# A change to a kernel

A Trainium2 kernel in raw Bass. Each change is traced through the code before it is run; then its result is given, and at the end why.

## The inputs

The reference program's inputs, by name, type and shape:

~~~text
x: float32 [6250, 32]
src: int32 [200000]
dst: int32 [200000]
edge_attr_3: float32 [200000, 3]
edge_attr_32: float32 [200000, 32]
L0_gnn_W: float32 [512, 32]
L0_gnn_b: float32 [32]
L1_gnn_w: float32 [4, 32, 32]
L1_gnn_fc_w: float32 [1, 64]
L1_gnn_fc_b: float32 [1]
L1_gnn_bias: float32 [32]
L2_gnn_W1a: float32 [32, 128]
L2_gnn_b1a: float32 [128]
L2_gnn_W2a: float32 [128, 32]
L2_gnn_b2a: float32 [32]
L2_gnn_W1b: float32 [32, 128]
L2_gnn_b1b: float32 [128]
L2_gnn_W2b: float32 [128, 32]
L2_gnn_b2b: float32 [32]
L3_gnn_lin0_w: float32 [32, 32]
L3_gnn_lin0_b: float32 [32]
L3_gnn_en1_w: float32 [128, 32]
L3_gnn_en1_b: float32 [128]
L3_gnn_en2_w: float32 [1024, 128]
L3_gnn_en2_b: float32 [1024]
L3_gnn_conv_bias: float32 [32]
L3_gnn_gru_wih: float32 [96, 32]
L3_gnn_gru_whh: float32 [96, 32]
L3_gnn_gru_bih: float32 [96]
L3_gnn_gru_bhh: float32 [96]
~~~

## The kernel

This version passes the check below. Parts that the changes do not touch are left out, as marked.

~~~python
import concourse.bass as bass
from concourse import mybir
from contextlib import ExitStack
F32 = mybir.dt.float32
I32 = mybir.dt.int32
ALU = mybir.AluOpType
ACT = mybir.ActivationFunctionType
AXX = mybir.AxisListType.X
P = 128
D = 32
ROW = 40
W_SRC, W_DST, W_SLO, W_DLO, W_A3, W_A32 = 0, 1, 2, 3, 4, 7
NY = 16
HEADS = 4
EH = 128
STEPS = 6
U = 4
Q = 4
class Kit:
    pass
class Steps:
    def __init__(self, engine, sem, base=0):
        self.engine, self.sem, self.base, self.n = engine, sem, base, 0
    def __call__(self, instruction):
        self.n += 1
        instruction.then_inc(self.sem, 1)
        self.engine.wait_ge(self.sem, self.base + self.n)
    def turn(self, i, each):
        return Steps(self.engine, self.sem, self.base + self.n + i * each)
# ... lines 30 to 34 left out
    k.NB = (k.N + P - 1) // P
    k.NP = k.NB * P
    k.LASTN = k.N - (k.NB - 1) * P
    k.G = 7
# ... lines 39 to 45 left out
    k.TURNS = k.NT // body
    k.BC = (k.NT + P - 1) // P
    return k
def semaphores(k, ctx, prefix=""):
# ... lines 50 to 56 left out
def spread(vector, parts=P):
    return vector.rearrange("(a f) -> a f", a=1).to_broadcast([parts, vector.shape[0]])
def column(vector):
    return vector.rearrange("(p a) -> p a", a=1)
def zero_psum(k, flat, banks, done):
    for b in range(banks):
        last = k.nc.tensor.matmul(flat[:, b * 512:(b + 1) * 512], k.zeros[:, 0:P], k.zeros[:, :],
                                  start=True, stop=True)
    last.then_inc(done, 1)
def layernorm_relu(k, step, x, h, big, small, squares_summed, scaled):
# ... lines 67 to 70 left out
    step(v.tensor_tensor(h[:, :, :], x[:, :, :], small[:, 0, :].unsqueeze(2).to_broadcast(wide), ALU.subtract))
    step(v.tensor_tensor(big[:, :, :], h[:, :, :], h[:, :, :], ALU.mult))
    step(v.tensor_reduce(small[:, 1, :], big[:, :, :], AXX, ALU.add))
    v.tensor_scalar(small[:, 1, :], small[:, 1, :], 1.0 / D, 1e-5, ALU.mult, ALU.add).then_inc(squares_summed, 1)
    step.engine.wait_ge(scaled, 1)
    step(v.reciprocal(small[:, 1, :], small[:, 1, :]))
    step(v.tensor_tensor(h[:, :, :], h[:, :, :], small[:, 1, :].unsqueeze(2).to_broadcast(wide), ALU.mult))
# ... lines 78 to 81 left out
def load_and_prepare(k, a):
    nc = k.nc
    with ExitStack() as ctx:
        sb = lambda n, s, d=F32: ctx.enter_context(nc.sbuf_tensor(n, s, d))
        sem = semaphores(k, ctx)
        en1_rows = sb("en1_rows", [EH, D])
        en2_rows = sb("en2_rows", [P, D * D // P, EH])
# ... lines 89 to 98 left out
        tp = ctx.enter_context(nc.psum_tensor("prep_tp", [P, 4, 512], F32))
# ... lines 100 to 105 left out
        def _(sp):
            def load(out, in_):
                sp.dma_start(out, in_).then_inc(loaded, 16)
                n_loads[0] += 1
            load(en1_rows[:, :], a["L3_gnn_en1_w"])
            load(en2_rows[:, :, :], rows_of(a["L3_gnn_en2_w"]))
            load(gru_rows[:, 0, :], a["L3_gnn_gru_wih"])
            load(gru_rows[:, 1, :], a["L3_gnn_gru_whh"])
            load(lin_rows[:, :], a["L3_gnn_lin0_w"])
            load(w0_rows[:, :, :], a["L0_gnn_W"].rearrange("(i j) o -> i j o", i=D))
            load(gru_b[:, 0, :], spread(a["L3_gnn_gru_bih"]))
            load(gru_b[:, 1, :], spread(a["L3_gnn_gru_bhh"]))
            load(fc[:, :], a["L1_gnn_fc_w"].to_broadcast([D, 2 * D]))
            load(w1_rows[:, :, :], a["L1_gnn_w"].rearrange("h f o -> f h o"))
            load(k.b0[:, :], spread(a["L0_gnn_b"]))
            load(k.w1[:, :], a["L1_gnn_w"].rearrange("h f o -> (h f) o"))
            load(k.fcb[:, :], spread(a["L1_gnn_fc_b"]))
            load(k.b1[:, :], spread(a["L1_gnn_bias"]))
            for n, s in enumerate("ab"):
                load(k.w2in[:, n, :], a[f"L2_gnn_W1{s}"])
                load(k.b2in[:, n:n + 1], column(a[f"L2_gnn_b1{s}"]))
                load(k.w2out[:, n, :], a[f"L2_gnn_W2{s}"])
# ... lines 128 to 134 stand in the diff
            load(k.X[0:k.LASTN, k.NB - 1, :], a["x"][(k.NB - 1) * P:k.N, :])
        @block.scalar
        def _(act):
            layernorm_root(k, act, small, squares_summed, scaled)
# ... lines 139 to 146 left out
        def _(pool):
# ... lines 148 to 150 left out
            step(nc.gpsimd.memset(k.zeros[:, :], 0.0))
            step = Steps(pool, consts)
            step(nc.gpsimd.iota(k.iota[:, :], [[1, P]], base=0, channel_multiplier=0,
                                allow_small_or_imprecise_dtypes=True))
            step(nc.gpsimd.memset(k.ident[:, :], 0.0))
            step(nc.gpsimd.memset(k.ones[:, :], 1.0))
            step(nc.gpsimd.affine_select(out=k.ident[:, :], in_=k.ident[:, :], compare_op=ALU.not_equal,
                                         fill=1.0, base=0, pattern=[[-1, P]], channel_multiplier=1))
            step(nc.gpsimd.affine_select(out=k.below[:, :], in_=k.ones[:, :], compare_op=ALU.is_gt,
                                         fill=0.0, base=0, pattern=[[1, P]], channel_multiplier=-1))
        @block.tensor
        def _(pe):
# ... lines 163 to 165 left out
            for c in range(8):
                flip(tp[:, c // 4, c % 4 * P:c % 4 * P + P], en2_rows[:, c, :], k.ident[:, :])
            flip(tp[0:D, 2, 0:EH], en1_rows[:, :], k.ident[:, :])
            for s in range(2):
                flip(tp[0:D, 2, P + s * 96:P + s * 96 + 96], gru_rows[:, s, :], k.ident[0:96, 0:96])
            flip(tp[0:D, 3, 0:D], lin_rows[:, :], k.ident[0:D, 0:D]).then_inc(turned, 1)
        @block.vector
        def _(dve):
# ... lines 174 to 176 left out
            v.memset(k.rgru[:, :], 0.0).then_inc(x_cleared, 1)
            dve.wait_ge(loaded, 16 * n_loads[0])
            step(v.tensor_copy(k.w0[:, :].rearrange("i (o j) -> i j o", j=NY), w0_rows[:, :, :]))
            for s in range(2):
                step(v.tensor_tensor(w1_fc[:, :, :], w1_rows[:, :, :],
                                     fc[:, s * D:s * D + D].unsqueeze(1).to_broadcast([D, HEADS, D]), ALU.mult))
                step(v.tensor_reduce(k.wa[:, s * HEADS:(s + 1) * HEADS], w1_fc[:, :, :], AXX, ALU.add))
            step(v.tensor_tensor(k.gate_b[:, 0:2 * D], gru_b[:, 0, 0:2 * D], gru_b[:, 1, 0:2 * D], ALU.add))
            step(v.tensor_copy(k.gate_b[:, 2 * D:4 * D].rearrange("p (s f) -> p s f", s=2), gru_b[:, :, 2 * D:3 * D]))
# ... lines 186 to 192 stand in the diff
            step(v.tensor_copy(k.rgru[D:2 * D, 3 * D:4 * D], tp[0:D, 2, P + 96 + 2 * D:P + 192]))
            step(v.tensor_copy(k.lin[:, :], tp[0:D, 3, 0:D]))
def place_edges(k, a):
    nc = k.nc
    T1 = k.TC + 1
    with ExitStack() as ctx:
        sb = lambda n, s, d=F32: ctx.enter_context(nc.sbuf_tensor(n, s, d))
        sem = semaphores(k, ctx)
# ... lines 201 to 209 left out
        last = sb("last", [P, 2, k.NB])
# ... lines 211 to 215 left out
        sums = ctx.enter_context(nc.psum_tensor("count_sums", [P, 2, 2, P], F32))
        loaded, cleared, counted, summed = sem("keys_in"), sem("keys_cleared"), sem("counted"), sem("summed")
# ... lines 218 to 220 left out
        def _(sp):
            sp.wait_ge(cleared, 1)
# ... lines 223 to 232 left out
        def _(pool):
            step = Steps(pool, numbered)
            step(nc.gpsimd.iota(tile_no[:, :], [[P, k.BC]], base=0, channel_multiplier=1,
                                allow_small_or_imprecise_dtypes=True))
        @block.tensor
        def _(pe):
            pe.wait_ge(counted, 1)
            for s in range(2):
                nc.tensor.matmul(sums[:, s, 0, 0:k.NB], k.ones[:, :], count[:, s, :], start=True, stop=True)
                done = nc.tensor.matmul(sums[:, s, 1, 0:k.NB], k.below[:, :], count[:, s, :], start=True, stop=True)
            done.then_inc(summed, 1)
        @block.vector
        def _(dve):
# ... lines 246 to 248 left out
            v.memset(keys[:, :, k.TC:T1], k.NB * P).then_inc(cleared, 1)
# ... lines 250 to 298 left out
def sort_edges(k, a):
# ... lines 300 to 303 left out
    with ExitStack() as ctx:
        sb = lambda n, s, d=F32: ctx.enter_context(nc.sbuf_tensor(n, s, d))
        sem = semaphores(k, ctx)
# ... lines 307 to 311 left out
        packed, free, put, cleared = sem("packed"), sem("rows_free"), sem("placed"), sem("rows_cleared")
# ... lines 313 to 318 left out
        def _(sp):
            sp.dma_start(attr3[:, 0:k.TC, :], a["edge_attr_3"][0:k.TC * P, :].rearrange("(p t) f -> p t f", p=P)).then_inc(loaded, 16)
            sp.dma_start(attr3[0:k.REM, k.TC, :], a["edge_attr_3"][k.TC * P:k.E, :]).then_inc(loaded, 16)
            sp.wait_ge(cleared, 2)
# ... lines 323 to 330 left out
        def _(dve):
            v = nc.vector
            for h in range(2):
                v.memset(rows[h][:, :, :], 0.0).then_inc(cleared, 1)
            dve.wait_ge(cleared, 2)
# ... lines 336 to 371 left out
def read_sorted(k):
    nc = k.nc
    C = k.NT // Q // Q
    with ExitStack() as ctx:
        sb = lambda n, s, d=F32: ctx.enter_context(nc.sbuf_tensor(n, s, d))
        sem = semaphores(k, ctx)
# ... lines 378 to 385 left out
        used, steps, made, stored = sem("sorted_used"), sem("read_steps"), sem("harm_made"), sem("harm_stored")
# ... lines 387 to 398 left out
        def _(act):
            with act.Fori(0, n // 2) as i:
                for h in range(2):
                    act.wait_ge(squared, 2 * i + h + 1)
                    nc.scalar.activation(t[:, :, 0], t[:, :, 0], ACT.Sqrt).then_inc(rooted, 1)
                    act.wait_ge(made, 2 * i + h + 1)
# ... lines 405 to 408 left out
        def _(dve):
# ... lines 410 to 414 left out
            with dve.Fori(0, n // 2) as i:
                for h in range(2):
# ... lines 417 to 463 left out
                    last.then_inc(made, 1)
                    dve.wait_ge(made, c + 1)
                    assert step.n == K
def project_nodes(k, name, src, rhs, width, sinks, sink, finish=None, store=None):
    nc, G = k.nc, k.G
    with ExitStack() as ctx:
        sb = lambda n, s, d=F32: ctx.enter_context(nc.sbuf_tensor(f"{name}_{n}", s, d))
        pb = lambda n, s: ctx.enter_context(nc.psum_tensor(f"{name}_{n}", s, F32))
        sem = semaphores(k, ctx, f"{name}_")
# ... lines 473 to 497 left out
        def _(act):
            act.sem_inc(multiplied, 1)
            with act.Fori(0, k.NG) as g:
                act.wait_ge(turned, g + 2)
                act.wait_ge(multiplied, g + 1)
                nc.scalar.activation(flat[:, :], turned_ps[:, 0:G * P], ACT.Copy).then_inc(flattened, 1)
# ... lines 504 to 525 left out
def harmonic_table(k):
    nc, G = k.nc, k.G
    with ExitStack() as ctx:
        sb = lambda n, s, d=F32: ctx.enter_context(nc.sbuf_tensor(n, s, d))
        sem = semaphores(k, ctx)
# ... lines 531 to 557 left out
        def _(act):
            with act.Fori(0, k.NG) as g:
                act.wait_ge(turned, g + 2)
                act.wait_ge(taken, g * G + 6)
                nc.scalar.activation(flat[:, :], turned_ps[:, 0:G * P], ACT.Copy).then_inc(flattened, 1)
# ... lines 563 to 577 left out
def gather(k, pool, s, c, q, free, copied, started, index, table, into, landed, before=0):
# ... lines 579 to 583 left out
    for u in range(U):
        g.indirect_dma_start(into[q][:, u, :], None, table,
                             bass.IndirectOffsetOnAxis(ap=index[q][:, u:u + 1], axis=0)).then_inc(landed[q], 16)
def one_hot_away(k, s, c, hot, near):
    for u in range(U):
        last = k.nc.scalar.activation(hot[:, u, :], k.iota[:, :], ACT.Abs, bias=k.neglo[s][:, bass.ds(c * U + u, 1)])
    last.then_inc(near, 1)
# ... lines 591 to 595 left out
def harmonic_layer(k):
    nc, s = k.nc, 1
    with ExitStack() as ctx:
        sb = lambda n, sh, d=F32: ctx.enter_context(nc.sbuf_tensor(n, sh, d))
        pb = lambda n, sh: ctx.enter_context(nc.psum_tensor(n, sh, F32))
        sem = semaphores(k, ctx)
        index = [sb(f"h_index{q}", [P, U], I32) for q in range(Q)]
        got = [sb(f"h_got{q}", [P, U, NY * D]) for q in range(Q)]
        harm = [sb(f"h_harm{q}", [P, U, NY]) for q in range(Q)]
        attr = [sb(f"h_attr{q}", [P, U, D]) for q in range(Q)]
        hot = [sb(f"h_hot{q}", [P, U, P]) for q in range(Q)]
        msg = [sb(f"h_msg{q}", [P, U, D]) for q in range(Q)]
# ... lines 608 to 611 left out
        sums = pb("h_sums", [P, 2048])
        turned_ps = [pb(f"h_turned_ps{h}", [D, U * P]) for h in range(2)]
        hidden_ps = [pb(f"h_hidden_ps{h}", [P, U * P]) for h in range(2)]
        free, copied, started = sem("h_free"), sem("h_copied"), sem("h_started")
        landed, base = k.landed, k.landed_base
        loaded = [sem(f"h_loaded{q}") for q in range(Q)]
        stored = [sem(f"h_stored{q}") for q in range(Q)]
        near, made, flipped, flat = sem("h_near"), sem("h_made"), sem("h_flipped"), sem("h_flat")
        hidden_done, hidden_made, multiplied, msg_made = sem("h_hid_done"), sem("h_hid_made"), sem("h_multiplied"), sem("h_msg_made")
# ... lines 621 to 637 left out
        def _(act):
            for q in range(Q):
                act.sem_inc(stored[q], 16)
            with act.Fori(0, k.TURNS) as i:
                for q in range(Q):
# ... lines 643 to 646 left out
                    nc.scalar.activation(turned[q % 2][:, :], turned_ps[q % 2][:, :], ACT.Copy).then_inc(flat, 1)
                    act.wait_ge(near, c + 1)
                    one_hot_of(k, hot[q]).then_inc(made, 1)
# ... lines 650 to 658 left out
        def _(pe):
            pe.sem_inc(free, Q)
            zero_psum(k, sums, 4, steps)
            with pe.Fori(0, k.TURNS) as i:
                for q in range(Q):
# ... lines 664 to 671 left out
                    pe.wait_ge(made, c + 1)
                    pe.wait_ge(msg_made, c + 3)
# ... lines 674 to 678 left out
        def _(dve):
            v = nc.vector
            dve.sem_inc(msg_made, 2)
            with dve.Fori(0, k.TURNS) as i:
                for q in range(Q):
                    c = i * Q + q
                    dve.wait_ge(msg_made, c + 1)
                    dve.wait_ge(landed[q], i * (16 * U) + (base + 16 * U))
# ... lines 687 to 693 left out
                    v.tensor_reduce(msg[q][:, :, :].rearrange("p u o -> p (u o)"),
                                    product[q % 2][:, :, :].rearrange("p u (o j) -> p (u o) j", j=NY), AXX, ALU.add).then_inc(msg_made, 1)
# ... lines 696 to 701 left out
def attention_tables(k):
    nc = k.nc
    with ExitStack() as ctx:
        sb = lambda n, s, d=F32: ctx.enter_context(nc.sbuf_tensor(n, s, d))
        sem = semaphores(k, ctx)
# ... lines 707 to 711 left out
        steps, ready, turned, reduced, spread_s, stored = (sem(f"at_{n}") for n in ("steps", "ready", "turned", "reduced", "spread", "stored"))
# ... lines 713 to 715 left out
        def _(dve):
# ... lines 717 to 721 left out
            v.tensor_reduce(least[:, 0:1], moved[:, :, :].rearrange("p b h -> p (b h)"), AXX, ALU.min).then_inc(ready, 1)
            dve.wait_ge(turned, 1)
            v.tensor_reduce(row[:, 0:1], ps[0:1, 0:P], AXX, ALU.min).then_inc(reduced, 1)
# ... lines 725 to 730 left out
        def _(pe):
            pe.wait_ge(ready, 1)
            nc.tensor.transpose(ps[0:1, 0:P], least[:, 0:1], k.ident[:, :]).then_inc(turned, 1)
# ... lines 734 to 741 left out
def attention_maxima(k):
    nc, s = k.nc, 0
    with ExitStack() as ctx:
        sb = lambda n, sh, d=F32: ctx.enter_context(nc.sbuf_tensor(n, sh, d))
        sem = semaphores(k, ctx)
        index = [sb(f"m_index{q}", [P, U], I32) for q in range(Q)]
        got = [sb(f"m_got{q}", [P, U, HEADS]) for q in range(Q)]
        hot = [sb(f"m_hot{q}", [P, U, P]) for q in range(Q)]
# ... lines 750 to 752 left out
        free, copied, started = sem("m_free"), sem("m_copied"), sem("m_started")
        landed, base = k.landed, k.landed_base
        near, made, diag_made, spread_s, taken, kept = (sem(f"m_{n}") for n in ("near", "made", "diag_made", "spread", "taken", "kept"))
# ... lines 756 to 762 left out
        def _(act):
            with act.Fori(0, k.TURNS) as i:
                for q in range(Q):
# ... lines 766 to 768 left out
                    act.wait_ge(near, c + 1)
                    one_hot_of(k, hot[q]).then_inc(made, 1)
        @block.tensor
        def _(pe):
            pe.sem_inc(free, Q)
            with pe.Fori(0, k.TURNS) as i:
                for q in range(Q):
                    c = i * Q + q
                    pe.wait_ge(made, c + 1)
# ... lines 778 to 784 left out
        def _(dve):
            v = nc.vector
            def keep(i, q):
                c, half = i * Q + q, q % 2
                dve.wait_ge(free, c + 1 + Q)
                v.tensor_reduce(best[half][:, :], spread_ps[half][:, :, :].rearrange("p u (h e) -> p (u h) e", h=HEADS),
                                AXX, ALU.max).then_inc(taken, 1)
# ... lines 792 to 797 left out
            def turn(i, first=False):
                for q in range(Q):
                    dve.wait_ge(landed[q], i * (16 * U) + (base + 16 * U))
                    wide = [P, U * HEADS, P]
                    v.tensor_tensor(diag[q % 2][:, :, :, :].rearrange("p u h e -> p (u h) e"),
                                    k.ident[:, :].unsqueeze(1).to_broadcast(wide),
                                    got[q][:, :, :].rearrange("p u h -> p (u h)").unsqueeze(2).to_broadcast(wide),
                                    ALU.mult).then_inc(diag_made, 1)
# ... lines 806 to 829 left out
def attention_layer(k):
    nc, s, W = k.nc, 0, HEADS * D + HEADS
    with ExitStack() as ctx:
        sb = lambda n, sh, d=F32: ctx.enter_context(nc.sbuf_tensor(n, sh, d))
        pb = lambda n, sh: ctx.enter_context(nc.psum_tensor(n, sh, F32))
        sem = semaphores(k, ctx)
        index = [sb(f"a_index{q}", [P, U], I32) for q in range(Q)]
        got = [sb(f"a_got{q}", [P, U, D + HEADS]) for q in range(Q)]
        hot = [sb(f"a_hot{q}", [P, U, P]) for q in range(Q)]
        cold = [sb(f"a_cold{h}", [P, U, P]) for h in range(2)]
        score = sb("a_score", [P, 2, U, HEADS])
        load = [sb(f"a_load{q}", [P, U, W]) for q in range(Q)]
        turned_ps = [pb(f"a_turned_ps{h}", [P, U * P]) for h in range(2)]
        own_ps = [pb(f"a_own_ps{h}", [P, 512]) for h in range(2)]
        sums = [pb(f"a_sums{h}", [P, U, 256]) for h in range(2)]
        free, copied, started = sem("a_free"), sem("a_copied"), sem("a_started")
        landed, base = k.landed, k.landed_base
        near, made, turned, flat, owned, steps, summed = (
            sem(f"a_{n}") for n in ("near", "made", "turned", "flat", "owned", "steps", "summed"))
        scored, powered, loaded, added = (sem(f"a_{n}") for n in ("scored", "powered", "loaded", "added"))
# ... lines 850 to 857 left out
        def _(act):
            def power(i, q):
                act.wait_ge(scored, i * Q + (q + 1))
                nc.scalar.activation(load[q % Q][:, :, HEADS * D:W], score[:, q % 2, :, :], ACT.Exp).then_inc(powered, 1)
            def turn(i, first=False):
                for q in range(Q):
# ... lines 864 to 866 left out
                    act.wait_ge(near, c + 1)
                    one_hot_of(k, hot[q]).then_inc(made, 1)
                    act.wait_ge(turned, c + 1)
                    nc.scalar.activation(cold[q % 2][:, :, :].rearrange("p u e -> p (u e)"), turned_ps[q % 2][:, :], ACT.Copy).then_inc(flat, 1)
# ... lines 871 to 877 left out
        def _(pe):
# ... lines 879 to 884 left out
            def turn(i, first=False):
                for q in range(Q):
                    c = i * Q + q
                    pe.wait_ge(made, c + 1)
# ... lines 889 to 906 left out
        def _(dve):
            v = nc.vector
            def rate(i, q):
                c = i * Q + q
                step = Steps(dve, steps, c * K)
                dve.wait_ge(landed[q], i * (16 * U) + (base + 16 * U))
# ... lines 913 to 952 left out
def attention_output(k):
    nc, G = k.nc, k.G
    with ExitStack() as ctx:
        sb = lambda n, s, d=F32: ctx.enter_context(nc.sbuf_tensor(n, s, d))
        sem = semaphores(k, ctx)
# ... lines 958 to 999 left out
        def _(act):
            with act.Fori(0, k.NG) as g:
                act.wait_ge(turned, g + 1)
                nc.scalar.activation(flat[:, :], turned_ps[:, 0:G * P], ACT.Copy).then_inc(flattened, 1)
            layernorm_root(k, act, small, squares_summed, scaled)
def node_networks(k):
    nc, G = k.nc, k.G
    half = G * P // 2
    with ExitStack() as ctx:
        sb = lambda n, s, d=F32: ctx.enter_context(nc.sbuf_tensor(n, s, d))
        sem = semaphores(k, ctx)
# ... lines 1011 to 1047 left out
        def _(act):
            with act.Fori(0, k.NG) as g:
                act.wait_ge(turned, g + 2)
                nc.scalar.activation(flat[:, :], turned_ps[:, 0:G * P], ACT.Copy).then_inc(flattened, 1)
# ... lines 1052 to 1057 left out
        def _(dve):
            with dve.Fori(0, k.NG) as g:
                dve.wait_ge(second_done, g + 1)
                for n, to in enumerate((k.first, second)):
                    nc.vector.tensor_tensor(to[:, bass.ds(g * G, G), :], outer_ps[:, n, 0:G * D].rearrange("p (j f) -> p j f", f=D),
                                            k.b2out[:, n, :].unsqueeze(1).to_broadcast([P, G, D]), ALU.add).then_inc(steps, 1)
# ... lines 1064 to 1068 left out
def gating_layer(k):
    nc, W = k.nc, 2 * D
    HALF = U // 2
    with ExitStack() as ctx:
        sb = lambda n, sh, d=F32: ctx.enter_context(nc.sbuf_tensor(n, sh, d))
        pb = lambda n, sh: ctx.enter_context(nc.psum_tensor(n, sh, F32))
        sem = semaphores(k, ctx)
        index = [sb(f"g_index{q}", [P, U], I32) for q in range(Q)]
        got = [sb(f"g_got{q}", [P, U, D]) for q in range(Q)]
        attr = [sb(f"g_attr{q}", [P, U, D]) for q in range(Q)]
        hot = [sb(f"g_hot{q}", [P, U, P]) for q in range(Q)]
        load = [sb(f"g_load{q}", [P, U, W]) for q in range(Q)]
        hidden = [sb(f"g_hidden{q}", [EH, HALF * P]) for q in range(Q)]
        weight = [sb(f"g_weight{q}", [P, HALF, D * D]) for q in range(Q)]
# ... lines 1083 to 1085 left out
        sums = [pb(f"g_sums{h}", [P, 512]) for h in range(2)]
        weight_ps = [pb(f"g_weight_ps{h}", [P, D * D]) for h in range(2)]
        free, copied, started = sem("g_free"), sem("g_copied"), sem("g_started")
        landed, base = k.landed, k.landed_base
# ... lines 1090 to 1092 left out
        near, made, squashed, gated_s, steps = (sem(f"g_{n}") for n in ("near", "made", "squashed", "gated_s", "steps"))
        summed, added, weighed, biased = (sem(f"g_{n}") for n in ("summed", "added", "weighed", "biased"))
        norms = [(sem(f"squares_summed{n}"), sem(f"scaled{n}")) for n in (3, 4)]
        chunks = k.TURNS * Q
        block = ctx.enter_context(nc.Block())
        @block.sync
        def _(sp):
            def put(s, i, q):
                sp.wait_ge(biased, (i * Q + q) * HALF + (s * chunks + 2) * HALF)
                sp.dma_start(k.weight_dram[q][:, bass.ds(i * (U * D * D) + s * (HALF * D * D), HALF * D * D)],
                             weight[q][:, :, :].rearrange("p u w -> p (u w)")).then_inc(stored[q], 16)
            for s in range(2):
                rows = k.edges[s].rearrange("(p t) w -> p t w", p=P)
                first = s * chunks
# ... lines 1107 to 1124 left out
        def _(pool):
            for s in range(2):
                with pool.Fori(0, k.TURNS) as i:
                    for q in range(Q):
                        gather(k, pool, s, i * Q + q, q, free, copied, started, index, k.second_table, got, landed, s * chunks)
        @block.scalar
        def _(act):
            for s in range(2):
                with act.Fori(0, k.TURNS) as i:
                    for q in range(Q):
                        c = i * Q + q
                        act.wait_ge(free, c + (s * chunks + 1))
                        one_hot_away(k, s, c, hot[q], near)
                        act.wait_ge(loaded[q], i * 16 + (s * k.TURNS + 1) * 16)
                        nc.scalar.activation(load[q][:, :, 0:D], attr[q][:, :, :], ACT.Sigmoid).then_inc(squashed, 1)
                        act.wait_ge(near, c + (s * chunks + 1))
                        one_hot_of(k, hot[q]).then_inc(made, 1)
# ... lines 1142 to 1144 left out
        def _(pe):
            pe.sem_inc(free, Q)
            for s in range(2):
                first = s * chunks
                with pe.Fori(0, k.TURNS) as i:
                    for q in range(Q):
                        c = i * Q + q
                        pe.wait_ge(fetched[q], i * 16 + (s * k.TURNS + 1) * 16)
                        for u in range(HALF):
# ... lines 1154 to 1160 stand in the diff
                        pe.wait_ge(added, c + (first + 1))
                        for u in range(U):
                            last = nc.tensor.matmul(sums[q % 2][:, u * W:(u + 1) * W], hot[q][:, u, :], load[q][:, u, :],
                                                    start=True, stop=True)
                        last.then_inc(free, 1)
        @block.vector
        def _(dve):
            v = nc.vector
            def add(s, i, q):
                c = i * Q + q
                step = Steps(dve, summed, (c + s * chunks) * U + 1)
                at = blocks_of(k, dve, s, c)
                dve.wait_ge(free, c + (s * chunks + 1 + Q))
                for u in range(U):
                    to = total[:, bass.ds(at[u], 1), :].rearrange("p a w -> p (a w)")
                    step(v.tensor_tensor(to, to, sums[q % 2][:, u * W:(u + 1) * W], ALU.add))
                dve.sem_inc(added, 1)
            dve.sem_inc(biased, HALF)
# ... lines 1179 to 1183 left out
            for s in range(2):
                def turn(i, opening=False):
                    for q in range(Q):
                        c = i * Q + q
# ... lines 1188 to 1194 stand in the diff
                        if q >= 1:
                            add(s, i, q - 1)
                        elif not opening:
                            add(s, i - 1, Q - 1)
# ... lines 1199 to 1205 left out
            step(v.tensor_tensor(quotient[:, :, :], quotient[:, :, :], total[:, :, D:W], ALU.mult))
# ... lines 1207 to 1212 left out
def edge_conditioned_layer(k, out):
    nc, s, G = k.nc, 1, k.G
    chunks = k.TURNS * Q
    W = 2 * D
    WIDE = D * D
    FOLD = 256
    V = U - 1
    with ExitStack() as ctx:
        sb = lambda n, sh, d=F32: ctx.enter_context(nc.sbuf_tensor(n, sh, d))
        sem = semaphores(k, ctx)
        index = [sb(f"e_index{h}", [P, 2 * U], I32) for h in range(2)]
        got = [sb(f"e_got{q}", [P, U, D]) for q in range(Q)]
        weight = [sb(f"e_weight{q}", [P, U, WIDE]) for q in range(Q)]
        hot = [sb(f"e_hot{q}", [P, U, P]) for q in range(Q)]
        msg = [sb(f"e_msg{q}", [P, U, D]) for q in range(Q)]
        both, both_flat = sb("e_both", [P, G, W]), sb("e_both_flat", [W, G * P])
        gates, fresh = sb("e_gates", [P, G, 4 * D]), sb("e_fresh", [P, G, D])
        node_ps = [ctx.enter_context(nc.psum_tensor(f"e_node{h}", [P, 1024], F32)) for h in range(2)]
        sums = ctx.enter_context(nc.psum_tensor("e_sums", [P, 2048], F32))
# ... lines 1232 to 1245 stand in the diff
        def _(sp):
            with sp.Fori(0, STEPS) as r:
                with sp.Fori(0, k.TURNS) as i:
                    for q in range(Q):
                        c = i * Q + q
                        sp.wait_ge(reached, r * chunks + c + 1)
                        sp.wait_ge(msg_made, r * chunks + c + 1)
                        sp.dma_start(weight[q][:, :, :].rearrange("p u w -> p (u w)"),
                                     k.weight_dram[q][:, bass.ds(i * (U * WIDE), U * WIDE)]).then_inc(loaded[q], 16)
            sp.wait_ge(cleared, 1)
# ... lines 1256 to 1259 left out
        def _(pool):
            g_ = nc.gpsimd
            def fill(h, t):
                g_.tensor_copy(index[h][:, :], k.other[s][:, bass.ds(t, 2 * U)]).then_inc(copied, 1)
            def turn(r, i, opening=False):
# ... lines 1265 to 1271 stand in the diff
                        at = q % 2 * U + u
                        g_.indirect_dma_start(got[q][:, u, :], None, k.round_table,
# ... lines 1274 to 1280 stand in the diff
                        pool.sem_inc(passed, 1)
                        fill(1, i * (Q * U) + 2 * U)
                    if q == 2:
                        for other in (0, 1):
                            pool.wait_ge(landed[other], done + 16 * U)
# ... lines 1286 to 1292 stand in the diff
                turn(r, 0, opening=True)
                with pool.Fori(1, k.TURNS) as i:
                    turn(r, i)
                pool.wait_ge(copied, (r + 1) * (2 * k.TURNS + 1))
        @block.scalar
# ... lines 1298 to 1303 stand in the diff
                        c = i * Q + q
                        act.wait_ge(free, r * chunks + c + 1)
# ... lines 1306 to 1311 stand in the diff
                    a_.activation(both_flat[:, :], node_ps[0][0:W, 0:G * P], ACT.Copy).then_inc(r_flat, 1)
                    act.wait_ge(r_gated, n + 1)
                    a_.activation(gates[:, :, 0:2 * D], gates[:, :, 0:2 * D], ACT.Sigmoid).then_inc(r_squashed, 1)
                    act.wait_ge(r_fresh, n + 1)
                    a_.activation(fresh[:, :, :], fresh[:, :, :], ACT.Tanh).then_inc(r_tanh, 1)
                act.wait_ge(r_steps, (r + 1) * (k.NG * RK) + 1)
                act.dma_start(rows_of(k.round_table), k.H[:, :, :]).then_inc(t_stored, 16)
        @block.tensor
        def _(pe):
            t_ = nc.tensor
            def gather_up(r, i, q):
                n = r * chunks + i * Q + q
                pe.wait_ge(made, n + 1)
                for u in range(V):
                    if u == 0:
# ... lines 1327 to 1333 stand in the diff
                last.then_inc(reached, 1)
            def add_up(r, i, q):
                n = r * chunks + i * Q + q
                at = blocks_of(k, pe, s, i * Q + q)
                pe.wait_ge(folded, n + 3)
                pe.wait_ge(msg_made, n + (Q + 1))
                for u in range(U):
                    last = t_.matmul(sums[:, bass.ds(at[u] * D, D)], k.ident[:, :] if u < V else hot[q][:, u, :], msg[q][:, u, :],
                                     start=False, stop=True, skip_group_check=True)
                last.then_inc(free, 1)
            def turn(r, i, opening=False):
# ... lines 1345 to 1348 left out
                    elif not opening:
                        add_up(r, i - 1, Q - 1)
            pe.sem_inc(free, Q)
# ... lines 1352 to 1358 stand in the diff
                add_up(r, k.TURNS - 1, Q - 1)
                with pe.Fori(0, k.NG) as g:
                    n = r * k.NG + g
                    pe.wait_ge(r_ready, n + 1)
                    pe.sem_inc(passed, 1)
                    for j in range(G):
                        last = t_.transpose(node_ps[0][0:W, j * P:(j + 1) * P], both[:, j, :], k.ident[:, :])
                    last.then_inc(r_turned, 1)
                    pe.wait_ge(r_flat, n + 1)
                    for j in range(G):
                        last = t_.matmul(node_ps[1][:, j * P:(j + 1) * P], both_flat[:, j * P:(j + 1) * P], k.rgru[:, :], start=True, stop=True)
                    last.then_inc(r_done, 1)
        @block.vector
        def _(dve):
# ... lines 1373 to 1379 stand in the diff
                dve.wait_ge(reached, n + (Q + 1))
                v.tensor_reduce(msg[q][:, 0:V, :], node_ps[q % 2][:, 0:V * FOLD].rearrange("p (u i o) -> p u o i", u=V, o=D),
                                AXX, ALU.add).then_inc(folded, 1)
            def turn(r, i, opening=False):
# ... lines 1384 to 1399 stand in the diff
            dve.sem_inc(folded, 2)
            with dve.Fori(0, STEPS) as r:
                turn(r, 0, opening=True)
                with dve.Fori(1, k.TURNS) as i:
                    turn(r, i)
                fold(r, k.TURNS - 1, Q - 1)
                dve.wait_ge(free, (r + 1) * chunks + Q)
                dve.sem_inc(passed, 1)
                with dve.Fori(0, k.NG) as g:
# ... lines 1409 to 1412 left out
                    z = both[:, :, 0:D]
                    total = sums[:, bass.ds(g * (G * D), G * D)].rearrange("p (j f) -> p j f", f=D)
                    step(v.tensor_tensor(z, total, k.conv_b[:, :].unsqueeze(1).to_broadcast(wide), ALU.add))
                    step(v.tensor_scalar(z, z, 0.0, None, ALU.max))
                    v.tensor_copy(both[:, :, D:W], k.H[:, at, :]).then_inc(r_ready, 1)
                    dve.wait_ge(r_done, n + 1)
                    v.tensor_tensor(gates[:, :, :], node_ps[1][:, 0:G * P].rearrange("p (j f) -> p j f", f=P),
                                    k.gate_b[:, :].unsqueeze(1).to_broadcast([P, G, P]), ALU.add).then_inc(r_gated, 1)
                    dve.wait_ge(r_squashed, n + 1)
                    reset, update = gates[:, :, 0:D], gates[:, :, D:2 * D]
                    step(v.tensor_tensor(fresh[:, :, :], reset, gates[:, :, 3 * D:4 * D], ALU.mult))
                    step(v.tensor_tensor(fresh[:, :, :], fresh[:, :, :], gates[:, :, 2 * D:3 * D], ALU.add))
                    dve.sem_inc(r_fresh, 1)
                    dve.wait_ge(r_tanh, n + 1)
                    step(v.tensor_tensor(z, both[:, :, D:W], fresh[:, :, :], ALU.subtract))
                    step(v.tensor_tensor(z, z, update, ALU.mult))
                    step(v.tensor_tensor(k.H[:, at, :], z, fresh[:, :, :], ALU.add))
                    assert step.n == RK
            v.tensor_tensor(k.X[:, :, :], k.X[:, :, :], k.H[:, :, :], ALU.add).then_inc(cleared, 1)
def build(nc, a, out):
# ... lines 1433 to 1444 left out
    k.hid_dram = dram("edge_hidden", [EH, k.NT * P])
    with ExitStack() as ctx:
        sb = lambda n, s, d=F32: ctx.enter_context(nc.sbuf_tensor(n, s, d))
        k.X = sb("X", [P, k.NB, D])
        k.H = sb("H", [P, k.NB, D])
        k.iota, k.ident, k.ones, k.below = (sb(n, [P, P]) for n in ("iota", "ident", "ones", "below"))
        k.zeros = sb("zeros", [P, 512])
        k.w0, k.b0 = sb("w0", [D, NY * D]), sb("b0", [P, D])
        k.wa, k.w1, k.fcb, k.b1 = sb("wa", [D, 2 * HEADS]), sb("w1", [P, D]), sb("fcb", [P, 1]), sb("b1", [P, D])
# ... lines 1454 to 1460 stand in the diff
        k.landed_last = [ctx.enter_context(nc.semaphore(f"landed_last{q}")) for q in range(Q)]
        k.sent = [ctx.enter_context(nc.semaphore(f"sent{h}")) for h in range(2)]
        k.landed_base = 0
# ... lines 1464 to 1474 left out
        with ExitStack() as inner:
            k.scores, k.most, k.own, k.pooled = (
                inner.enter_context(nc.sbuf_tensor(n, [P, k.NB, w], F32))
# ... lines 1478 to 1490 left out
        def relu_of_sum(v, step, g, product):
            step(v.tensor_tensor(k.H[:, g, :], product, k.lin_b[:, :].unsqueeze(1).to_broadcast([P, k.G, D]), ALU.add))
# ... lines 1493 to 1506 left out
~~~

## The check

Each version is built for the chip and then run in the instruction-level simulator with its race detector on. The run must end, and the outputs must be finite and agree with the reference within bounds. A version can fail by a data race, a semaphore race, a deadlock, NaN or inf, wrong values, a read of memory that it has not written, or a refusal by the build. The simulator fills memory that was never written with NaN and refuses most reads of bytes that still belong to an earlier tile.

## Change 1, to the kernel above

~~~diff
--- before.py
+++ after.py
@@ -128,7 +128,7 @@
                 load(k.b2out[:, n, :], spread(a[f"L2_gnn_b2{s}"]))
             load(k.lin_b[:, :], spread(a["L3_gnn_lin0_b"]))
             load(k.en1_b[:, :], column(a["L3_gnn_en1_b"]))
-            load(k.en2_b[:, :], spread(a["L3_gnn_en2_b"]))
+            load(k.en2_b[:, 0, :], spread(a["L3_gnn_en2_b"]))
             load(k.conv_b[:, :], spread(a["L3_gnn_conv_bias"]))
             sp.wait_ge(x_cleared, 1)
             load(k.X[:, 0:k.NB - 1, :], rows_of(a["x"][0:(k.NB - 1) * P, :]))
@@ -186,7 +186,9 @@
             layernorm_relu(k, step, k.X, k.H, big, small, squares_summed, scaled)
             dve.wait_ge(turned, 1)
             for c in range(8):
-                step(v.tensor_copy(k.w2[:, c * P:(c + 1) * P], tp[:, c // 4, c % 4 * P:c % 4 * P + P]))
+                step(v.tensor_copy(k.w2[:, 0, c * P:(c + 1) * P], tp[:, c // 4, c % 4 * P:c % 4 * P + P]))
+            for w in (k.w2, k.en2_b):
+                step(v.tensor_copy(w[:, 1, :].rearrange("p (o i) -> p i o", i=D), w[:, 0, :].rearrange("p (i o) -> p i o", o=D)))
             step(v.tensor_copy(k.en1[:, :], tp[0:D, 2, 0:EH]))
             step(v.tensor_copy(k.rgru[0:D, 0:3 * D], tp[0:D, 2, P:P + 96]))
             step(v.tensor_copy(k.rgru[D:2 * D, 0:2 * D], tp[0:D, 2, P + 96:P + 96 + 2 * D]))
@@ -1154,7 +1156,7 @@
                             pe.wait_ge(biased, c * HALF + (first * HALF + u + 1))
                             for m in range(2):
                                 last = nc.tensor.matmul(weight_ps[u][:, m * 512:(m + 1) * 512], hidden[q][:, u * P:(u + 1) * P],
-                                                        k.w2[:, m * 512:(m + 1) * 512], start=True, stop=True)
+                                                        k.w2[:, s * u, m * 512:(m + 1) * 512], start=True, stop=True)
                             last.then_inc(weighed, 1)
                         pe.wait_ge(made, c + (first + 1))
                         pe.wait_ge(gated_s, c + (first + 1))
@@ -1188,7 +1190,7 @@
                         dve.wait_ge(stored[q], i * 16 + (s * k.TURNS + 1) * 16)
                         for u in range(HALF):
                             dve.wait_ge(weighed, c * HALF + (s * chunks * HALF + u + 1))
-                            v.tensor_tensor(weight[q][:, u, :], weight_ps[u][:, :], k.en2_b[:, :], ALU.add).then_inc(biased, 1)
+                            v.tensor_tensor(weight[q][:, u, :], weight_ps[u][:, :], k.en2_b[:, s * u, :], ALU.add).then_inc(biased, 1)
                         dve.wait_ge(landed[q], i * (16 * U) + (base + (s * k.TURNS + 1) * 16 * U))
                         dve.wait_ge(squashed, c + (s * chunks + 1))
                         v.tensor_tensor(load[q][:, :, D:W], load[q][:, :, 0:D], got[q][:, :, :], ALU.mult).then_inc(gated_s, 1)
@@ -1232,14 +1234,16 @@
         landed, base = k.landed_last, 0
         loaded = [sem(f"e_loaded{q}") for q in range(Q)]
         copied, started = sem("e_copied"), sem("e_started")
-        near, made, scaled_a, scaled_b, msg_made, reached, folded, free = (
-            sem(f"e_{n}") for n in ("near", "made", "scaled_a", "scaled_b", "msg_made", "reached", "folded", "free"))
+        near, made, scaled_a, scaled_v, scaled_b, msg_made, reached, folded, free = (
+            sem(f"e_{n}") for n in ("near", "made", "scaled_a", "scaled_v", "scaled_b", "msg_made", "reached", "folded", "free"))
+        spread_x = sem("e_spread_x")
         t_stored = sem("et_stored")
         r_ready, r_turned, r_flat, r_done, r_gated, r_squashed, r_fresh, r_tanh, r_steps = (
             sem(f"er_{n}") for n in ("ready", "turned", "flat", "done", "gated", "squashed", "fresh", "tanh", "steps"))
         passed = sem("e_passed")
-        cleared, cleared_ps = sem("e_cleared"), sem("e_cleared_ps")
+        cleared = sem("e_cleared")
         RK = 7
+        x_ps = [sums[:, 2048 - (2 - h) * (U * D):2048 - (1 - h) * (U * D)] for h in range(2)]
         block = ctx.enter_context(nc.Block())
         n_out = out.shape[0]
         @block.sync
@@ -1265,7 +1269,7 @@
                 for q in range(Q):
                     c = i * Q + q
                     done = (r * k.TURNS + i) * (16 * U)
-                    pool.wait_ge(scaled_b, r * chunks + c + 1)
+                    pool.wait_ge(spread_x, r * chunks + c + 1)
                     pool.wait_ge(copied, r * (2 * k.TURNS + 1) + i * 2 + (q // 2 + 1))
                     pool.sem_inc(started, 1)
                     for u in range(U):
@@ -1274,7 +1278,7 @@
                                               bass.IndirectOffsetOnAxis(ap=index[q // 2][:, at:at + 1], axis=0)).then_inc(landed[q], 16)
                     if q == 0:
                         if opening:
-                            pool.wait_ge(scaled_b, r * chunks + Q)
+                            pool.wait_ge(spread_x, r * chunks + Q)
                         else:
                             for other in (2, 3):
                                 pool.wait_ge(landed[other], done)
@@ -1286,7 +1290,7 @@
                         pool.sem_inc(passed, 1)
                         fill(0, i * (Q * U) + Q * U)
             with pool.Fori(0, STEPS) as r:
-                pool.wait_ge(scaled_b, r * chunks + Q)
+                pool.wait_ge(spread_x, r * chunks + Q)
                 pool.sem_inc(passed, 1)
                 fill(0, 0)
                 pool.wait_ge(t_stored, r * 16 + 16)
@@ -1298,6 +1302,7 @@
         def _(act):
             a_ = nc.scalar
             act.dma_start(rows_of(k.round_table), k.H[:, :, :]).then_inc(t_stored, 16)
+            act.sem_inc(spread_x, Q)
             with act.Fori(0, STEPS) as r:
                 with act.Fori(0, k.TURNS) as i:
                     for q in range(Q):
@@ -1306,6 +1311,9 @@
                         one_hot_away(k, s, c, hot[q], near)
                         act.wait_ge(near, r * chunks + c + 1)
                         one_hot_of(k, hot[q]).then_inc(made, 1)
+                        act.wait_ge(landed[q], (r * k.TURNS + i) * (16 * U) + (base + 16 * U))
+                        act.wait_ge(scaled_b, r * chunks + c + (Q - 1))
+                        a_.activation(x_ps[q % 2], got[q][:, :, :].rearrange("p u i -> p (u i)"), ACT.Copy).then_inc(spread_x, 1)
                 with act.Fori(0, k.NG) as g:
                     n = r * k.NG + g
                     act.wait_ge(r_turned, n + 1)
@@ -1327,7 +1335,7 @@
                         pe.wait_ge(folded, n + 1)
                         pe.wait_ge(scaled_a, n + 1)
                     if u == 2:
-                        pe.wait_ge(scaled_b, n + (Q + 1))
+                        pe.wait_ge(scaled_v, n + 1)
                     for m in range(4):
                         last = t_.matmul(node_ps[q % 2][:, u * FOLD:(u + 1) * FOLD], hot[q][:, u, :],
                                          weight[q][:, u, m * FOLD:(m + 1) * FOLD], start=m == 0, stop=m == 3)
@@ -1352,7 +1360,9 @@
             pe.sem_inc(reached, Q)
             with pe.Fori(0, STEPS) as r:
                 pe.wait_ge(r_steps, r * (k.NG * RK) + 1)
-                zero_psum(k, sums, 4, cleared_ps)
+                for b in range(0, k.NB * D, 512):
+                    e = min(b + 512, k.NB * D)
+                    t_.matmul(sums[:, b:e], k.zeros[:, 0:P], k.zeros[:, 0:e - b], start=True, stop=True)
                 turn(r, 0, opening=True)
                 with pe.Fori(1, k.TURNS) as i:
                     turn(r, i)
@@ -1373,7 +1383,7 @@
             v = nc.vector
             def scale(q, a, b, done):
                 w = weight[q][:, a:b, :].rearrange("p u (i o) -> p (u i) o", o=D)
-                x = got[q][:, a:b, :].rearrange("p u i -> p (u i)").unsqueeze(2).to_broadcast([P, (b - a) * D, D])
+                x = x_ps[q % 2][:, a * D:b * D].unsqueeze(2).to_broadcast([P, (b - a) * D, D])
                 v.tensor_tensor(w, w, x, ALU.mult).then_inc(done, 1)
             def fold(r, i, q):
                 n = r * chunks + i * Q + q
@@ -1384,16 +1394,19 @@
                 for q in range(Q):
                     n = r * chunks + i * Q + q
                     dve.wait_ge(loaded[q], (r * k.TURNS + i) * 16 + 16)
-                    dve.wait_ge(landed[q], (r * k.TURNS + i) * (16 * U) + (base + 16 * U))
+                    dve.wait_ge(spread_x, n + (Q + 1))
                     scale(q, 0, 2, scaled_a)
-                    scale(q, 2, U, scaled_b)
+                    scale(q, 2, V, scaled_v)
+                    w = weight[q][:, V, :].rearrange("p (o i) -> p o i", i=D)
+                    x = x_ps[q % 2][:, V * D:U * D].unsqueeze(1).to_broadcast([P, D, D])
+                    v.tensor_tensor(w, w, x, ALU.mult).then_inc(scaled_b, 1)
                     if q >= 1:
                         fold(r, i, q - 1)
                     elif not opening:
                         fold(r, i - 1, Q - 1)
                     dve.wait_ge(scaled_b, n + (Q + 1))
                     dve.wait_ge(free, n + 1)
-                    v.tensor_reduce(msg[q][:, V, :], weight[q][:, V, :].rearrange("p (i o) -> p o i", o=D), AXX, ALU.add).then_inc(msg_made, 1)
+                    v.tensor_reduce(msg[q][:, V, :], weight[q][:, V, :].rearrange("p (o i) -> p o i", i=D), AXX, ALU.add).then_inc(msg_made, 1)
             dve.sem_inc(r_steps, 1)
             dve.sem_inc(scaled_b, Q)
             dve.sem_inc(msg_made, Q)
@@ -1454,7 +1467,7 @@
         k.w2in, k.b2in = sb("w2in", [D, 2, 128]), sb("b2in", [128, 2])
         k.w2out, k.b2out = sb("w2out", [128, 2, D]), sb("b2out", [P, 2, D])
         k.lin, k.lin_b, k.en1, k.en1_b = sb("lin", [D, D]), sb("lin_b", [P, D]), sb("en1", [D, EH]), sb("en1_b", [EH, 1])
-        k.w2, k.en2_b, k.conv_b = sb("w2", [EH, D * D]), sb("en2_b", [P, D * D]), sb("conv_b", [P, D])
+        k.w2, k.en2_b, k.conv_b = sb("w2", [EH, 2, D * D]), sb("en2_b", [P, 2, D * D]), sb("conv_b", [P, D])
         k.rgru, k.gate_b = sb("rgru", [2 * D, 4 * D]), sb("gate_b", [P, 4 * D])
         k.tile_block = sb("tile_block", [1, 2, U + k.BC * P], I32)
         k.landed = [ctx.enter_context(nc.semaphore(f"landed{q}")) for q in range(Q)]
~~~

### Trace

1. The hunks, in order.
- Load: the `en2_b` DMA lands in plane 0 of a `[P, 2, D*D]` tensor.
- Prepare: the `w2` copies go to plane 0; two vector copies fill plane 1 of `k.w2` and `k.en2_b` with `(i o)` turned to `(o i)`.
- Gating matmul: the moving operand is `k.w2[:, s * u, ...]`.
- Gating bias: `k.en2_b[:, s * u, :]`.
- Edge layer names: new `scaled_v`, `spread_x`; `cleared_ps` gone; `x_ps[h]` are slices of PSUM `sums`.
- Three pool waits move from `scaled_b` to `spread_x`.
- Scalar: `sem_inc(spread_x, Q)`; a new Copy `got[q]` to `x_ps[q % 2]`.
- Tensor: `u == 2` waits on `scaled_v`; `zero_psum` becomes a loop up to `k.NB * D`.
- Vector: `scale` reads `x_ps`; the `landed` wait becomes a `spread_x` wait; tile `V` is scaled and reduced as `(o i)`.
- Build: `w2` and `en2_b` double, 8 KiB more per partition in all.

2. Plane 1. Both copies follow `dve.wait_ge(loaded, 16 * n_loads[0])` and `dve.wait_ge(turned, 1)`, and every `step` waits for its own completion, so plane 0 is written first. Both views are `[128, 32, 32]` in order `p i o`: input column `i*32+o` goes to output column `o*32+i`. The two planes are disjoint bytes.

3. Plane choice. `s * u` with `s` and `u` in {0, 1} is a Python int, equal to 1 only for `s=1, u=1`. `put` writes at `i*4096 + s*2048`, so the edge layer's tile index is `s*2 + u`, and plane 1 feeds tile 3 = `V`. Weight and bias use the same plane. The multiply broadcasts `x` along `o` (`unsqueeze(1)`) over `p o i`, and the reduce runs over the innermost `i`. Tiles 0 to 2 keep `(i o)`, as `scale` and `fold` expect. The arithmetic is unchanged.

4. Geometry. `U * D = 128`. `x_ps[0] = sums[:, 1792:1920]`, `x_ps[1] = sums[:, 1920:2048]`. A bank holds 512 fp32 columns; `node_ps` takes 2 + 2 banks and `sums` 4, so `sums` is bank-aligned. Both halves lie in its fourth bank, columns 1536 to 2047, on all 128 partitions. `add_up` writes `sums[:, at[u]*32 : at[u]*32+32]`. `NB` is `(k.N + P - 1) // P`; the line that sets `k.N` is left out. The zeroing loop of the node phase reads groups of `G*D = 224` columns; for `NB <= 48` the sums stay out of the fourth bank, for `NB` 49 to 56 they share it, above 56 they overlap `x_ps`.

5. Operands. The Copy writes fp32 to PSUM from ScalarE, a 4-byte write. Each multiply has one PSUM tensor input and an SBUF in-place operand. The zeroing matmuls have `e - b <= 512` columns starting on a bank edge. GpSimd never touches `x_ps`.

6. `got[q]` reuse. `spread_x` starts at 4; the copy of chunk n brings it to n+5. The pool waits `spread_x >= n+1` before gathering chunk n, which is the copy of chunk n-4, the last reader of the same `got[q]`. Chunk 0 needs 1, met by the seed; chunk 4 needs 5, the copy of chunk 0. The vector engine no longer reads `got`. The waits for `r*chunks + 4` mean the copy of the previous round's last chunk is done, and that copy followed its `landed[3]` wait, while earlier copies' `landed` waits precede it on the scalar sequencer. The `landed[q]` count moved unchanged: `r=0, i=0` gives 64, four gathers of 16.

7. Same-half order. Vector waits `spread_x >= n+5`, the copy of chunk n, before reading `x_ps[q % 2]`. `scaled_b` starts at 4 and reaches m+5 with chunk m's third multiply. The copy of chunk n waits `scaled_b >= n + 3`, so m = n-2, the previous reader of the same half. That is the last of three vector reads, on a strict FIFO queue. Bytes of one half are ordered both ways.

8. The other half: can the copy of chunk n+1 overlap the multiplies of chunk n?
- Chunk 0: copy waits `scaled_b >= 3`, met by the seed; `spread_x` becomes 5; vector starts three multiplies reading columns 1792 to 1919.
- Chunk 1: scalar waits `free >= 2` (seed 4), `near`, `landed[1] >= 64`, then `scaled_b >= 4`, met by the seed alone. It writes columns 1920 to 2047.
- Vector's reads of chunk 0 wait for nothing from copy 1, and copy 1 waits for nothing from them; `scaled_b >= 5` would be needed.
- Middle, n = 9: copy needs `scaled_b >= 12`, chunk 7 done, while vector works on chunk 8. `free >= 10` means `add_up` of chunk 5 only.
- The last chunk of a round behaves the same against the one before it.
The Trainium skill, PSUM — Partial Sum Buffer, states that any two different engines on one bank and quadrant at once collide, disjoint columns included, and that guarding must go by bank, not by address. A ScalarE write and a VectorE read of the fourth bank are unordered from chunk 1 on. This is a bank conflict, present for any `NB`.

9. Tensor against the fourth bank. The zeroing at `r=0` waits only `r_steps >= 1`, the seed, and now signals nothing. If `NB > 48` it and `add_up` write the fourth bank unordered with copy 0 and the multiplies, an earlier conflict of the same kind. If `NB <= 48` this place is clear. The removed `cleared_ps` increment has no printed waiter; `add_up` follows the zeroing on the same engine, where the Trainium skill, TensorE: Matmul & The Clock Gate, has matmuls start and end in program order. `start=True` writes zeros to every column up to `NB*32`, so `start=False` adds onto zero.

10. `scaled_v`. No seed; chunk n brings it to n+1, which `gather_up` awaits at `u == 2` before reading `weight[q][:, 2, :]`. Tiles 0 and 1 are covered by `scaled_a >= n+1`. The tensor engine loops over `range(V)` and never reads tile 3. The reload of `weight[q]` waits `reached` and `msg_made`, and the reduce behind `msg_made` waits `scaled_b >= n+5`.

11. Cycles. Copy n needs gather n, `free` from chunk n-4 and `scaled_b` from n-2. Gather n needs copy n-4. Vector n needs copy n. `made` is raised before the new waits. Across rounds, chunk 0 of round r+1 needs `t_stored`, issued by scalar after its node loop and before its next chunk loop. Every dependency points backward, so no hang arises.

12. Weighing. Values, counts and operands hold in steps 2, 3, 5, 6, 7, 10 and 11. The fault of step 8 is a missing order on every schedule: `act.wait_ge(scaled_b, r * chunks + c + (Q - 1))` guards the half, not the bank that both halves share. Step 9 can only add a conflict of the same class. The Trainium skill does not say how a simulator's detector treats disjoint columns of a bank, which leaves some room for a pass. The forecast is a data race, reported as a PSUM bank conflict in the first turn of the edge layer.

Verdict before the run: it fails with a data race (chance of passing: 30 in 100).

### Result

The version failed with a data race.

~~~text
PsumBankConflict: PSUM bank conflict (core 0): Activation WRITE(e_sums) and the earlier PE WRITE(e_sums) both use PSUM bank 7, partitions 0-31, and nothing orders them: the earlier instruction is PE instruction #17157 and engine Activation is only synchronized with PE instructions through #17153.
Prior Instruction I-9327 :  PE Matmult out=[dt.float32@e_sums_set+1536:[[2048, 128], [1, 32]]] in=[dt.float32@zeros_set:[[512, 128], [1, 32]], dt.float32@zeros_set:[[512, 128], [1, 128]]] start_tensor_calc=True stop_tensor_calc=True tile_size=(128, 128) tile_position=(0, 0) 
Current Instruction I-9152 : ACT Activation wait:S[e_scaled_b]>=R[Activation_tmp_9149] out=[dt.float32@e_sums_set+1792:[[2048, 128], [1, 128]]] in=[dt.float32@e_got0_set:[[128, 128], [1, 128]], 0, 1, 0] func=ActivationFunctionType.Copy  update:S[e_spread_x]++1
~~~

## Trying a fix

Step 9 found it: PE #17157 zeroes e_sums columns 1536 to 1663, so NB is 52, unordered with the e_got0 Copy at +1792 in bank 7. Step 8's conflict also needs curing. Each node_ps second bank has spare columns; orders with its gather matmuls and fold suffice.

~~~diff
--- before.py
+++ after.py
@@ -1244,5 +1244,5 @@
         cleared = sem("e_cleared")
         RK = 7
-        x_ps = [sums[:, 2048 - (2 - h) * (U * D):2048 - (1 - h) * (U * D)] for h in range(2)]
+        x_ps = [node_ps[h][:, V * FOLD:V * FOLD + U * D] for h in range(2)]
         block = ctx.enter_context(nc.Block())
         n_out = out.shape[0]
@@ -1313,5 +1313,5 @@
                         one_hot_of(k, hot[q]).then_inc(made, 1)
                         act.wait_ge(landed[q], (r * k.TURNS + i) * (16 * U) + (base + 16 * U))
-                        act.wait_ge(scaled_b, r * chunks + c + (Q - 1))
+                        act.wait_ge(folded, r * chunks + c + 1)
                         a_.activation(x_ps[q % 2], got[q][:, :, :].rearrange("p u i -> p (u i)"), ACT.Copy).then_inc(spread_x, 1)
                 with act.Fori(0, k.NG) as g:
@@ -1337,4 +1337,5 @@
                     if u == 2:
                         pe.wait_ge(scaled_v, n + 1)
+                        pe.wait_ge(scaled_b, n + (Q + 1))
                     for m in range(4):
                         last = t_.matmul(node_ps[q % 2][:, u * FOLD:(u + 1) * FOLD], hot[q][:, u, :],
~~~

The halves now lie in different banks. Copy n follows fold n-2, the bank's last reader, and the third tile's matmuls follow all reads of x. The node phase overwrites these columns, but ACT's r_steps wait orders the next round's copies after it. No wait closes a cycle. The remaining risk is the unprinted group geometry: likely G divides 52; otherwise the shortened zeroing would leave read columns unwritten. Chance of passing: 88 in 100.

The patched version passed the check.

The run confirms placement and waits together, not each alone; the patched version was not run on a chip. It cures the fault. "so NB is 52" is false: the write is 32 columns, 1536 to 1567, so `NB` is 49. "likely G divides 52" is false too: `k.G = 7` is printed, and 7 does not divide 52. It divides 49, as 7 groups of 7; the line that sets `k.NG` is left out. It gives up the third tile's overlap with tile `V`'s multiply; running that multiply before tile 2's would let `scaled_v` alone serve, without bringing that overlap back (not run).

## Why change 1 failed

Two engines must be ordered per PSUM bank and quadrant, whatever the columns: the Trainium skill, PSUM — Partial Sum Buffer. The original also zeroed this bank, but ScalarE never wrote `sums`, and VectorE read it after `dve.wait_ge(free, (r + 1) * chunks + Q)`. By that page a chip raises a collision error and mostly drops the ScalarE write if the accesses overlap in time (not run).

The trace in hindsight. The outcome was reached through a second fault. Step 12 rested on step 8, ScalarE writing one half while VectorE reads the other. The message reports step 9's pair, left conditional on `NB`. It shows that the detector flags disjoint columns of a bank.

Step 4 is false in "The zeroing loop of the node phase reads groups of `G*D = 224` columns": the zeroing loop writes up to 512 columns per trip, and the node-phase add reads 224.

Step 9 is false where it calls `add_up` unordered with copy 0. The `add_up` of chunk 0 waits `folded >= 3`, the fold of chunk 0, which VectorE runs after the multiplies that waited for copy 0. Where it reaches the fourth bank, `add_up` is unordered with later copies and multiplies, such as those of chunk 2.

Step 8's counts hold. Its conflict was not reported, since the run stopped first; the patched version lacks it, with the halves in different banks, one in each `node_ps` tensor.

To carry over. When a change places a new buffer in spare columns of an existing PSUM tensor, convert its columns to banks and list every engine that touches those banks, including zeroing matmuls that signal nothing. Check the first trip, where seeded semaphores satisfy the waits without ordering anything.
